# A change to a kernel

A Trainium2 kernel in raw Bass. Each change is traced through the code before it is run; then its result is given, and at the end why.

## The inputs

From the reference program:

~~~python
kernel_name = 'mk_gnn_preln_d4_gnn_r8_3448a7'
~~~

The reference program's inputs, by name, type and shape:

~~~text
x: float32 [12500, 16]
src: int32 [412500]
dst: int32 [412500]
edge_attr_16: float32 [412500, 16]
edge_attr_6: float32 [412500, 6]
edge_attr_8: float32 [412500, 8]
edge_type_90: int32 [412500]
edge_weight: float32 [412500]
node_vec1: float32 [12500, 1]
L0_gnn_weight: float32 [16]
L0_gnn_self_loop_weight: float32 []
L1_gnn_W_msg_tp: float32 [16, 8, 16]
L1_gnn_W_msg_lin: float32 [16, 16]
L1_gnn_W_upd_tp: float32 [16, 16, 16]
L1_gnn_W_upd_lin: float32 [16, 16]
L2_gnn_Ws: float32 [16, 16]
L2_gnn_Wa: float32 [1, 48]
L2_gnn_weight: float32 [30, 16, 16]
L2_gnn_w_comp: float32 [90, 30]
L3_gnn_kW1: float32 [6, 128]
L3_gnn_kb1: float32 [128]
L3_gnn_kW2: float32 [128, 128]
L3_gnn_kb2: float32 [128]
L3_gnn_kW3: float32 [128, 256]
L3_gnn_kb3: float32 [256]
L3_gnn_root_W: float32 [4, 16, 16]
L3_gnn_root_b: float32 [4, 16]
~~~

## The kernel

This version passes the check below. Parts that the changes do not touch are left out, as marked.

~~~python
from contextlib import ExitStack, contextmanager
import numpy as np
import concourse.bass as bass
from concourse import mybir
F32 = mybir.dt.float32
I32 = mybir.dt.int32
BF16 = mybir.dt.bfloat16
F16 = mybir.dt.float16
F8 = mybir.dt.float8e4
ALU = mybir.AluOpType
ACT = mybir.ActivationFunctionType
AX = mybir.AxisListType.X
P = 128
N = 12500
E = 412500
D = 16
NQ = -(-N // P)
NP_ = P * NQ
C = 16
G = 4
GROUPS = C // G
HALVES = 2
RING = 4
T = -(-E // (P * C * HALVES)) * C * HALVES
EP = P * T
TURNS = T // (C * HALVES)
DD = D * D
CHUNKS = T // C
CE = C * P
GE = G * P
RELS = 90
BASES = 30
KDIM = 128
EDIM = 6
# ... lines 35 to 40 left out
RCOLS = RANGE // BANK
KT = -(-RANGE // P)
PIECES = 3
LAST = RANGE - (KT - 1) * P
QUARTERS = ((0, 1, 2), (3, 4, 5), (6, 7, 8), (9, 10, 11, 12))
# ... lines 46 to 51 stand in the diff
class Chain:
    def __init__(self, eng, sem, base=0):
        self.eng, self.sem, self.base, self.n = eng, sem, base, 0
    def step(self, ins):
        ins.then_inc(self.sem, 1)
        self.n += 1
        self.eng.wait_ge(self.sem, self.base + self.n)
# ... lines 59 to 61 left out
def phase(nc, *names):
    sems = [nc.alloc_semaphore(unique(nc, n)) for n in names]
    with nc.Block() as block:
        yield (block, *sems)
    nc.clear_and_free_semaphores(sems)
    nc.all_engine_barrier()
# ... lines 68 to 70 left out
def bcast(ap, axis, n):
    v = ap.unsqueeze(axis)
    return v.broadcast_to([n if k == axis else s for k, s in enumerate(v.shape)])
def build(nc, a, out):
    with ExitStack() as ctx:
        def sb(name, shape, dt=F32, where=ctx):
            return where.enter_context(nc.sbuf_tensor(unique(nc, name), shape, dt))
        def ps(name, shape, where, dt=F32):
            return where.enter_context(nc.psum_tensor(unique(nc, name), shape, dt))
        def dram(name, shape, dt=F32):
            return nc.dram_tensor(name, shape, dt).ap()
        table16 = dram("table16", (NP_, D))
        table32 = dram("table32", (NP_, 2 * D))
        sums16 = dram("sums16", (EP + P, D))
# ... lines 85 to 96 stand in the diff
        tmp = sb("tmp", [P, NQ * D])
        rows = sb("rows", [P, NQ * 2 * D])
        x3, h3, tmp3 = (v[:, :].rearrange("p (q f) -> p q f", f=D) for v in (x, h, tmp))
        rows3 = rows[:, :].rearrange("p (q f) -> p q f", f=2 * D)
        stat = sb("stat", [P, 4, NQ])
        cont = sb("cont", [P, T])
        contz = sb("contz", [P, T])
# ... lines 104 to 116 left out
        lanes = sb("lanes", [P, KT])
# ... lines 118 to 123 left out
        zero_b = sb("zero_b", [P, 512], BF16)
# ... lines 125 to 142 left out
        SB = dict(locals())
# ... lines 144 to 248 left out
    c.step(dve.scalar_tensor_tensor(out=rest, in0=whole, scalar=-float(base), in1=key, op0=ALU.mult, op1=ALU.add))
    c.step(dve.tensor_scalar(t_f, rest, 0.0, None, ALU.is_lt))
    c.step(dve.tensor_tensor(whole, whole, t_f, ALU.subtract))
    c.step(dve.scalar_tensor_tensor(out=rest, in0=t_f, scalar=float(base), in1=rest, op0=ALU.mult, op1=ALU.add))
    c.step(dve.tensor_scalar(t_f, rest, float(base), None, ALU.is_ge))
    c.step(dve.tensor_tensor(whole, whole, t_f, ALU.add))
    c.step(dve.scalar_tensor_tensor(out=rest, in0=t_f, scalar=-float(base), in1=rest, op0=ALU.mult, op1=ALU.add))
def destinations(nc, a, SB):
    cont, contz, joins = SB["cont"], SB["contz"], SB["joins"]
    with ExitStack() as ctx:
        ti = ctx.enter_context(nc.sbuf_tensor(unique(nc, "ends_i32"), [P, T], I32))
        tmp = ctx.enter_context(nc.sbuf_tensor(unique(nc, "ends_tmp"), [P, T], F32))
        tf = ctx.enter_context(nc.sbuf_tensor(unique(nc, "ends_f32"), [P, T], F32))
# ... lines 262 to 313 left out
def source_places(nc, a, SB):
    with ExitStack() as ctx:
        ti = ctx.enter_context(nc.sbuf_tensor(unique(nc, "starts_i32"), [P, T], I32))
        tf = ctx.enter_context(nc.sbuf_tensor(unique(nc, "starts_f32"), [P, T], F32))
        tmp = ctx.enter_context(nc.sbuf_tensor(unique(nc, "starts_tmp"), [P, T], F32))
        with phase(nc, "loaded", "dve_step") as (block, loaded, dve_step):
            @block.sync
            def _(sp):
                sp.dma_start(ti[:, :], a["src"]).then_inc(loaded, 16)
            @block.vector
            def _(dve):
                c = Chain(dve, dve_step)
                dve.wait_ge(loaded, 16)
                c.step(dve.tensor_copy(tf[:, :], ti[:, :]))
                split_index(dve, c, tf[:, :], RANGE, SB["srange"][:, :], SB["splace"][:, :], ti[:, :], tmp[:, :])
def source_rows(nc, a, SB):
    with ExitStack() as ctx:
        def sb(name, shape, dt):
# ... lines 332 to 340 stand in the diff
                sp.dma_start(types_i[:, :], a["edge_type_90"].rearrange("(p t) -> p t", p=P)).then_inc(types_in, 16)
# ... lines 342 to 350 stand in the diff
                c = Chain(dve, dve_step)
                dve.wait_ge(loaded, 16)
                c.step(dve.tensor_copy(key[:, :], ti[:, :]))
# ... lines 354 to 361 stand in the diff
        comp = ctx.enter_context(nc.sbuf_tensor(unique(nc, "comp"), [BASES, RELS], F32))
        made = ctx.enter_context(nc.sbuf_tensor(unique(nc, "rel_made"), [RELS, D, D], F32))
        back = ctx.enter_context(nc.sbuf_tensor(unique(nc, "rel_back"), [RELS, D, D], F32))
# ... lines 365 to 367 left out
        p_rel = ctx.enter_context(nc.psum_tensor(unique(nc, "p_rel"), [RELS, DD], F32))
# ... lines 369 to 371 left out
        with phase(nc, "loaded", "rep_made", "pe_done", "copied", "stored", "reloaded", "dve_step") as (
                block, loaded, rep_made, pe_done, copied, stored, reloaded, dve_step):
            @block.sync
            def _(sp):
                sp.dma_start(basis[:, :, :], a["rel_basis"]).then_inc(loaded, 16)
                sp.dma_start(comp[:, :], a["rel_comp"]).then_inc(loaded, 16)
                sp.dma_start(ws[:, :], a["L2_gnn_Ws"]).then_inc(loaded, 16)
                sp.dma_start(wa[:, :], a["wa_cols"]).then_inc(loaded, 16)
                sp.wait_ge(copied, 1)
                sp.dma_start(SB["rel_flat"].rearrange("(i r o) -> r i o", i=D, r=RELS), made[:, :, :]).then_inc(stored, 16)
# ... lines 382 to 384 left out
            def _(pe):
                pe.wait_ge(loaded, 64)
# ... lines 387 to 393 left out
            def _(dve):
                dve.wait_ge(loaded, 64)
# ... lines 396 to 455 left out
def gather_chunk(pool, dst, width, table, idx, done, tiles=C):
    for j in range(tiles):
        pool.indirect_dma_start(
            out=dst[:, j * width:(j + 1) * width], out_offset=None, in_=table,
            in_offset=bass.IndirectOffsetOnAxis(ap=idx[:, j:j + 1], axis=0)).then_inc(done, 16)
def edge_pass(nc, a, SB, kind, table):
    W = 32 if kind == "relational" else 16
    F = 32 if kind == "relational" else 16
    X = {"weighted": 4, "relational": 4, "kernel_net": 0, "kernel_kept": 4}[kind]
    FW = D + 1 if kind == "relational" else D
    fold = SB["fold_rel"] if kind == "relational" else SB["fold"]
    XH = -(-X // 4)
    XC = X * P // max(XH, 1)
    J0 = C - X
    AHEAD = 1 if kind == "relational" else 2
    XE = X * P
    copies = kind != "kernel_net"
    sums = SB["sums32"] if F == 32 else SB["sums16"]
    sums_v = sums[0:EP, :].rearrange("(p t) f -> p (t f)", p=P)
    cont, contz = SB["cont"], SB["contz"]
    tail = SB["agg"]
    with ExitStack() as ctx:
        def sb(name, shape, dt=F32):
# ... lines 479 to 494 stand in the diff
            in_row = [ps(f"in_row{k}", [P, 512])[:, 0:X * FW] for k in range(HALVES)]
# ... lines 496 to 502 stand in the diff
        if kind != "weighted":
            prod = sb("prod", [P, 2, G * DD])
        if kind == "kernel_kept":
            rows_p = [ps(f"rows_p{k}", [P, 512])[:, 0:J0 * W] for k in range(HALVES)]
            w_in = sb("w_in", [P, HALVES, GROUPS, G * DD])
        elif kind != "weighted":
            wmat = [ps(f"wmat{k}", [P, G * DD]) for k in range(2)]
        if kind == "relational":
            types = sb("types", [RELS, HALVES, CE], F16)
            onehot = sb("onehot", [RELS, HALVES, CE], BF16)
            attr = sb("attr", [P, HALVES, C * D])
# ... lines 514 to 516 left out
        if kind == "kernel_net":
            attr = sb("attr", [EDIM, HALVES, CE])
            h1p = [ps(f"h1p{k}", [P, GE]) for k in range(2)]
            h2p = [ps(f"h2p{k}", [P, GE]) for k in range(2)]
# ... lines 521 to 540 stand in the diff
                def load_whole():
                    for t in range(KT - 1):
                        sp.dma_start(whole[:, t, :].rearrange("r (o f) -> r o f", o=OWNERS), table_v[t * P:(t + 1) * P, :, :]).then_inc(S["whole_in"], 16)
                    sp.wait_ge(S["whole_clear"], 1)
# ... lines 545 to 616 stand in the diff
                    if at is None or at >= RING:
                        if kind == "kernel_kept":
# ... lines 619 to 625 stand in the diff
            @block.tensor
            def _(pe):
                def in_place_sums(b, quarters):
                    for q in quarters:
                        for t in QUARTERS[q]:
                            for s in range(PIECES if t < KT - 1 else 1):
                                for h in range(XH):
                                    mm = pe.matmul(in_place[b][:, h, :], tparts[:, s, t, :], place_hot[:, b, t, h * XC:(h + 1) * XC],
                                                   start=(t == 0 and s == 0), stop=(t == KT - 1))
                        if q == 3:
                            mm.then_inc(S["in_place_made"], 1)
                def in_row_sums(k, b):
                    pe.wait_ge(S["fetched"], k + 1)
                    pe.wait_ge(S["picked_made"], k + 2)
                    for j in range(X):
                        mm = pe.matmul(in_row[b][:, j * FW:(j + 1) * FW], picked[:, j * P:(j + 1) * P], fold[:, :], start=True, stop=True)
                    mm.then_inc(S["in_row_made"], 1)
                def fetch_ahead(k, b, at):
                    if at is None or at + 2 < CHUNKS:
                        pe.wait_ge(S["places_hot"], k + 3)
# ... lines 646 to 655 left out
                if X:
                    pe.wait_ge(S["parts_made"], 1)
# ... lines 658 to 723 left out
            def _(act):
# ... lines 725 to 743 left out
                    turns(act, turn)
                    return
                def spread_mask(k, b, first):
# ... lines 747 to 801 stand in the diff
                if X:
                    dve.memset(whole[:, KT - 1, :], 0.0).then_inc(S["whole_clear"], 1)
                dve.memset(run[:, 1, :, :], 0.0).then_inc(S["run_cleared"], 1)
                dve.wait_ge(S["run_cleared"], 1)
                if kind != "weighted":
                    dve.sem_inc(w_used, 2)
                if kind == "kernel_net":
                    for n in ("h1_ready", "h2_ready", "h2_made", "w_made", "w_copied"):
                        dve.sem_inc(S[n], 2)
                def hot_relations(k, i, b, at):
                    dve.wait_ge(attr_in[b], (i + 1) * 32)
                    if at is None or at >= HALVES:
                        dve.wait_ge(w_made, (k - 1) * GROUPS)
                    dve.tensor_scalar(onehot[:, b, :], types[:, b, :], SB["iota_col"][0:RELS, 0:1], None, ALU.is_equal).then_inc(S["hot_made"], 1)
                def hot_places(i, b, first):
                    k = i * HALVES + b
                    if not first:
                        dve.wait_ge(S["hot_used"], i * HALVES + (b - 1))
                    for j in range(C):
                        t = bass.ds(k * C + j, 1)
# ... lines 822 to 834 stand in the diff
                    dve.wait_ge(S["in_row_made"], k + 1)
                    c.step(dve.tensor_copy(rows_x[:, :, 0:FW], in_row[b].rearrange("p (j f) -> p j f", f=FW)))
                    dve.sem_inc(S["fetched"], 1)
                def chunk(k, r, q, at):
                    i, b = q * (RING // HALVES) + r // HALVES, r % HALVES
# ... lines 840 to 855 stand in the diff
                        if kind == "relational":
                            dve.wait_ge(attr_in[b], (i + 1) * 32)
                            av = attr[:, b, :].rearrange("p (j f) -> p j f", f=D)
                            c.step(dve.tensor_tensor(eprod[:, :].rearrange("p (j f) -> p j f", f=D), av, bcast(SB["wvec"][:, D:2 * D], 1, C), ALU.mult))
                            c.step(dve.tensor_reduce(esum[:, :], eprod[:, :].rearrange("p (j f) -> p j f", f=D), AX, ALU.add))
                        if kind == "kernel_kept":
                            dve.wait_ge(S["rows_made"], k + 1)
                        else:
                            dve.wait_ge(got_in[r], (q + 1) * (16 * J0))
# ... lines 865 to 871 stand in the diff
                                else:
                                    dve.wait_ge(S["in_row_made"], k + 1)
                                    rows_g = in_row[b].rearrange("p (j f) -> p j f", f=FW)
# ... lines 875 to 883 stand in the diff
                                w = wcopy[:, g, :]
                                rows_g = rows_v[:, g * G:(g + 1) * G, 0:D]
                            else:
                                dve.wait_ge(w_made, s0 + g + 1)
                                w = wmat[g % 2][:, :]
                                rows_g = rows_v[:, g * G:(g + 1) * G, 0:D]
                            dve.tensor_tensor(
                                prod[:, g % 2, :].rearrange("p (j o i) -> p j o i", j=G, o=D),
                                w.rearrange("p (j o i) -> p j o i", j=G, o=D),
                                bcast(rows_g, 2, D), ALU.mult).then_inc(w_used, 1)
                        def reduce(g):
                            dve.wait_ge(w_used, s0 + g + 1 + 2)
# ... lines 896 to 909 left out
                        if kind == "kernel_kept":
                            dve.sem_inc(S["rows_read"], 1)
                            dve.sem_inc(S["fetched"], 1)
                    if kind == "relational":
                        dve.sem_inc(got_used[r], 1)
                        c.step(dve.tensor_tensor(msg[:, b, D:2 * D, :], msg[:, b, 0:D, :], bcast(emix[:, :], 1, D), ALU.mult))
                    if kind == "kernel_net":
                        dve.sem_inc(got_used[r], 1)
                    if kind != "weighted":
                        dve.sem_inc(attr_used[b], 1)
# ... lines 920 to 922 left out
                    if copies:
                        dve.wait_ge(S["mask_made"], k + 1)
                        if not first:
                            dve.wait_ge(out_made, k - 1)
                    c.step(dve.tensor_tensor_scan(
                        run[:, b, :, :].rearrange("p f j -> p (f j)"), mask[:, b, :, :].rearrange("p f j -> p (f j)"),
                        msg[:, b, :, :].rearrange("p f j -> p (f j)"), 0.0, ALU.mult, ALU.add))
# ... lines 930 to 940 stand in the diff
                    dve.wait_ge(S["whole_in"], 16 * (KT - 1 + PIECES))
                    c = Chain(dve, S["whole_step"])
                    c.step(dve.tensor_scalar(whole[:, :, :], whole[:, :, :], 1.0 / HOT_IS, None, ALU.mult))
                    c.step(dve.tensor_copy(tparts[:, 0, :, :], whole[:, :, :]))
                    for s in range(1, PIECES):
                        c.step(dve.tensor_tensor(whole[:, :, :], whole[:, :, :], tparts[:, s - 1, :, :], ALU.subtract))
                        c.step(dve.tensor_copy(tparts[:, s, :, :], whole[:, :, :]))
                    for s in range(1, PIECES):
# ... lines 949 to 954 stand in the diff
                    dve.sem_inc(S["picked_made"], 1)
# ... lines 956 to 961 stand in the diff
                    dve.wait_ge(S["hot_used"], TURNS * HALVES)
                    dve.tensor_copy(SB["inv_deg"][:, :], hist[:, :])
def node_slots(nc, SB):
    deg, node_at, stat = SB["inv_deg"], SB["node_at"], SB["stat"]
    incl, has, t2 = stat[:, 0, :], stat[:, 1, :], stat[:, 2, :]
    with ExitStack() as ctx:
# ... lines 968 to 970 left out
        with phase(nc, "scanned", "offset", "dve_step") as (block, scanned, offset, dve_step):
            @block.tensor
            def _(pe):
                pe.wait_ge(scanned, 1)
                pe.matmul(off[:, :], SB["upper"][:, :], incl[:, NQ - 1:NQ], start=True, stop=True).then_inc(offset, 1)
            @block.vector
            def _(dve):
# ... lines 978 to 981 left out
                dve.tensor_tensor_scan(incl, ones[:, :], deg[:, :], 0.0, ALU.mult, ALU.add).then_inc(scanned, 1)
# ... lines 983 to 994 left out
def collect(nc, SB, sums, F, depth=None):
# ... lines 996 to 1075 left out
def rows_unsorted(nc, a, SB, table):
# ... lines 1077 to 1080 left out
    with ExitStack() as ctx:
        def sb(name, shape, dt=F32):
            return ctx.enter_context(nc.sbuf_tensor(unique(nc, name), shape, dt))
# ... lines 1084 to 1086 left out
        key = sb("key", [P, GE])
        own = sb("own", [P, GE])
# ... lines 1089 to 1096 left out
        with phase(nc, "zeroed", "table_in", "key_in", "hot_made", "placed", "picked_made", "rows_made", "found_made", "stored", "dve_step") as (
# ... lines 1098 to 1133 left out
            def _(dve):
                def turn(k, first):
# ... lines 1136 to 1139 left out
                    for t in range(KT):
                        ins = dve.tensor_scalar(hot[:, t, :], place[:, :], SB["lanes"][:, t:t + 1], None, ALU.is_equal)
# ... lines 1142 to 1160 left out
def edge_pass_scatter(nc, a, SB):
    SPLITS = 3
    clear_added(nc, SB)
    with ExitStack() as late:
        result = SB["rows"][:, 0:RANGE]
        ctx = late.enter_context(ExitStack())
        def sb(name, shape, dt=F32):
            return ctx.enter_context(nc.sbuf_tensor(unique(nc, name), shape, dt))
        cont, contz = SB["cont"], SB["contz"]
        starts_v = SB["starts"][0:EP, :].rearrange("(p t) f -> p (t f)", p=P)
        attr = sb("attr", [P, HALVES, CE])
# ... lines 1172 to 1184 left out
        before = agg_b[:, HALVES * ADDED * P:(HALVES + 1) * ADDED * P].rearrange("p (y q) -> p y q", y=ADDED)
# ... lines 1186 to 1190 left out
        key = sb("key", [P, ADDED])
# ... lines 1192 to 1198 left out
        with ExitStack() as pctx:
            acc = [pctx.enter_context(nc.psum_tensor(unique(nc, f"acc{k}"), [P, 512], F32)) for k in range(BANK)]
            xrep = [pctx.enter_context(nc.psum_tensor(unique(nc, f"xrep{k}"), [P, GE], F32)) for k in range(2)]
            msg = pctx.enter_context(nc.psum_tensor(unique(nc, "msg"), [P, 512], F32))
# ... lines 1203 to 1205 left out
            with phase(nc, *names) as (block, *sems):
                S = dict(zip(names, sems))
                attr_in, st_in, src_in = ([S[f"{n}0"], S[f"{n}1"]] for n in ("attr_in", "st_in", "src_in"))
# ... lines 1209 to 1344 left out
                def _(dve):
# ... lines 1346 to 1380 left out
                    def spread_out(k, b, c, at):
# ... lines 1382 to 1385 left out
                        for s in range(SPLITS):
                            ins = dve.tensor_tensor(
# ... lines 1388 to 1520 left out
def sum_unsorted(nc, a, SB, sums, F):
# ... lines 1522 to 1526 left out
    with ExitStack() as ctx:
        def sb(name, shape, dt=F32):
            return ctx.enter_context(nc.sbuf_tensor(unique(nc, name), shape, dt))
        result = sb("result", [P, RANGE])
        keys_i = sb("keys_i", [P, C], I32)
        msg = sb("msg", [P, C, D])
        key = sb("key", [P, C])
# ... lines 1534 to 1543 left out
        acc = [ctx.enter_context(nc.psum_tensor(unique(nc, f"acc{k}"), [P, 512], F32)) for k in range(BANK)]
        tp = [ctx.enter_context(nc.psum_tensor(unique(nc, f"tp{k}"), [P, 512], F32)) for k in range(2)]
        with phase(nc, "loaded", "spread_made", "hot_made", "hot_used", "dve_step", "summed", "turned_p", "turned_s", "stored", "back") as (
# ... lines 1547 to 1552 left out
            def _(sp):
                def part_sums(part):
                    def load(k, first):
                        if part or not first:
                            sp.wait_ge(hot_used, (part * CHUNKS + k) * C)
                        src = sums[0:EP, :].rearrange("(p t) f -> p t f", p=P)
# ... lines 1559 to 1599 left out
            def _(dve):
                def part_sums(part):
                    def prepare(k, first):
# ... lines 1603 to 1607 left out
                        for o in range(OWNERS):
                            ins = dve.tensor_scalar(owner[:, o, :], owner_f[:, :], float(o), None, ALU.is_equal)
# ... lines 1610 to 1615 left out
                        for s in range(SPLITS):
                            ins = dve.tensor_tensor(
# ... lines 1618 to 1632 left out
                    for c in range(BANK):
                        ins = dve.tensor_copy(result[:, c * RCOLS:(c + 1) * RCOLS], acc[c][:, 0:RCOLS])
# ... lines 1635 to 1644 left out
def node_update_1(nc, SB):
# ... lines 1646 to 1649 left out
    with ExitStack() as ctx:
# ... lines 1651 to 1659 left out
        with phase(nc, "turned", "turn_taken", "mapped", "map_taken", "w_made", "w_used", "reduced", "silu_made",
# ... lines 1661 to 1698 left out
            def _(dve):
# ... lines 1700 to 1706 left out
                for n in range(BLOCKS):
# ... lines 1708 to 1711 left out
                    for half in range(-(-places // 4)):
                        m = min(4, places - 4 * half)
                        ins = dve.tensor_tensor(
# ... lines 1715 to 1782 left out
def finish(nc, SB, out):
# ... lines 1784 to 1786 left out
    with phase(nc, "made", "stored") as (block, made, stored):
        @block.vector
        def _(dve):
            dve.tensor_tensor(tmp[:, :], x[:, :], h[:, :], ALU.add).then_inc(made, 1)
        @block.sync
        def _(sp):
            sp.wait_ge(made, 1)
# ... lines 1794 to 1796 left out
def layout(inputs):
# ... lines 1798 to 1803 left out
    def lanes():
        rows = np.arange(P)[:, None] + P * np.arange(KT)[None, :]
        rows[:, KT - 1] = np.where(np.arange(P) < PIECES * LAST, (KT - 1) * P + np.arange(P) % LAST, -1)
        return rows.astype(np.float32)
    out = {
# ... lines 1809 to 1811 left out
        "edge_weight": edges(a["edge_weight"]),
        "edge_attr_16": edges(a["edge_attr_16"]).reshape(P, T * D),
        "edge_attr_8": across(a["edge_attr_8"]),
        "edge_attr_6": across(a["edge_attr_6"]),
        "edge_type_90": np.ascontiguousarray(edges(a["edge_type_90"]).T).reshape(EP),
        "L0_gnn_weight": a["L0_gnn_weight"],
# ... lines 1818 to 1824 stand in the diff
        "src_row": np.ascontiguousarray(edges(a["src"], N).T).reshape(P, T),
        "L1_gnn_W_msg_lin": a["L1_gnn_W_msg_lin"],
        "w_upd": a["L1_gnn_W_upd_tp"].transpose(1, 2, 0).reshape(D, DD),
        "L1_gnn_W_upd_lin": a["L1_gnn_W_upd_lin"],
        "L2_gnn_Ws": a["L2_gnn_Ws"],
        "wa_cols": a["L2_gnn_Wa"].reshape(3, D).T,
# ... lines 1831 to 1854 left out
~~~

## The check

Each version is built for the chip and then run in the instruction-level simulator with its race detector on. The run must end, and the outputs must be finite and agree with the reference within bounds. A version can fail by a data race, a semaphore race, a deadlock, NaN or inf, wrong values, a read of memory that it has not written, or a refusal by the build. The simulator fills memory that was never written with NaN and refuses most reads of bytes that still belong to an earlier tile.

## Change 1, to the kernel above

~~~diff
--- before.py
+++ after.py
@@ -46,6 +46,7 @@
 PLACE_SHIFT = 2.0 ** -12
 HOT_SLOPE = 2.0 ** 22
 HOT_IS = 2.0 ** -5
+FETCH = 4 * P
 ADDED = 10
 HOT = C - ADDED
 BLOCKS = -(-NQ // 8)
@@ -85,12 +86,13 @@
         sums32 = dram("sums32", (EP + P, 2 * D))
         scattered = dram("scattered", (NP_, D))
         added = [dram(f"added{y}", (NP_ + P, D)) for y in range(ADDED)]
-        place_row = dram("place_row", (EP + 2 * CE,))
-        range_row = dram("range_row", (EP + 2 * CE,), F16)
+        place_row = dram("place_row", (CHUNKS, CE), F16)
+        range_row = dram("range_row", (CHUNKS, CE), F16)
+        fetch_row = dram("fetch_row", (CHUNKS + RING, 2 * FETCH), F16)
         starts = dram("starts", (EP + NP_, D))
         rel_flat = dram("rel_flat", (D * RELS * D,))
         type_row = dram("type_row", (EP,), F16)
-        kept = [dram(f"kept{b}", (TURNS * GROUPS, P, G * DD)) for b in range(HALVES)]
+        kept = [dram(f"kept{b}", (TURNS * GROUPS // 2, P, 2 * G * DD)) for b in range(HALVES)]
         x = sb("x", [P, NQ * D])
         h = sb("h", [P, NQ * D])
         agg = sb("agg", [P, NQ * 2 * D])
@@ -332,9 +334,9 @@
             return ctx.enter_context(nc.sbuf_tensor(unique(nc, name), shape, dt))
         ti, tf = sb("rows_i", [P, T], I32), sb("rows_t", [P, T], F32)
         key, own = sb("rows_key", [P, T], F32), sb("rows_own", [P, T], F32)
-        place32, range16 = sb("place32", [P, T], F32), sb("range16", [P, T], F16)
+        place16, range16 = tf[:, 0:T // 2].bitcast(F16), tf[:, T // 2:T].bitcast(F16)
         types_i, types16 = sb("types_i", [P, T], I32), sb("types16", [P, T], F16)
-        with phase(nc, "loaded", "types_in", "types_made", "made", "stored", "dve_step") as (block, loaded, types_in, types_made, made, stored, dve_step):
+        with phase(nc, "loaded", "types_in", "types_made", "made", "rowed", "stored", "dve_step") as (block, loaded, types_in, types_made, made, rowed, stored, dve_step):
             @block.sync
             def _(sp):
                 sp.dma_start(ti[:, :], a["src_row"]).then_inc(loaded, 16)
@@ -342,9 +344,13 @@
                 sp.wait_ge(types_made, 1)
                 sp.dma_start(SB["type_row"].rearrange("(p t) -> p t", p=P), types16[:, :]).then_inc(stored, 16)
                 sp.wait_ge(made, 1)
-                for row, v in ((SB["place_row"], place32), (SB["range_row"], range16)):
-                    sp.dma_start(row[0:EP].rearrange("(p t) -> p t", p=P), v[:, :]).then_inc(stored, 16)
-                    sp.dma_start(row[EP:EP + 2 * CE].rearrange("(p t) -> p t", p=P), v[:, 0:2 * C]).then_inc(stored, 16)
+                for row, v in ((SB["place_row"], place16), (SB["range_row"], range16)):
+                    sp.dma_start(row.rearrange("k e -> (k e)").rearrange("(p t) -> p t", p=P), v).then_inc(rowed, 16)
+                sp.wait_ge(rowed, 32)
+                for n, row in enumerate((SB["place_row"], SB["range_row"])):
+                    at = slice(n * FETCH, (n + 1) * FETCH)
+                    sp.dma_start(SB["fetch_row"][0:CHUNKS, at], row[:, CE - FETCH:CE]).then_inc(stored, 16)
+                    sp.dma_start(SB["fetch_row"][CHUNKS:CHUNKS + RING, at], row[0:RING, CE - FETCH:CE]).then_inc(stored, 16)
                 sp.wait_ge(stored, 80)
             @block.vector
             def _(dve):
@@ -354,8 +360,8 @@
                 dve.wait_ge(types_in, 16)
                 dve.tensor_copy(types16[:, :], types_i[:, :]).then_inc(types_made, 1)
                 split_index(dve, c, key[:, :], RANGE, own[:, :], key[:, :], ti[:, :], tf[:, :])
-                c.step(dve.tensor_scalar(place32[:, :], key[:, :], PLACE_SHIFT, None, ALU.add))
-                dve.tensor_copy(range16[:, :], own[:, :]).then_inc(made, 1)
+                c.step(dve.tensor_copy(place16, key[:, :]))
+                dve.tensor_copy(range16, own[:, :]).then_inc(made, 1)
 def relation_weights(nc, a, SB):
     with ExitStack() as ctx:
         basis = ctx.enter_context(nc.sbuf_tensor(unique(nc, "basis"), [BASES, D, D], F32))
@@ -479,16 +485,16 @@
             return ctx.enter_context(nc.sbuf_tensor(unique(nc, name), shape, dt))
         def ps(name, shape):
             return ctx.enter_context(nc.psum_tensor(unique(nc, name), shape, F32))
+        src_at = sb("src_at", [P, T], I32)
         idx = sb("idx", [P, RING, C], I32)
         got = sb("got", [P, RING, C * W])
         msg = sb("msg", [P, HALVES, F, C])
         mask = sb("mask", [P, HALVES, F, C])
         run = sb("run", [P, HALVES, F, C])
-        outb = sb("outb", [P, HALVES, C, F])
+        outb = sb("outb", [P, RING, C, F])
         if X:
             tparts = sb("tparts", [P, PIECES, KT, P], BF16)
-            place_b = sb("place_b", [P, HALVES, XE])
-            range_b = sb("range_b", [P, HALVES, XE], F16)
+            fetch_b = sb("fetch_b", [P, RING, 2 * FETCH], F16)
             place_hot = sb("place_hot", [P, HALVES, KT, XE], F8)
             picked = sb("picked", [P, XE])
             in_place = [ps(f"in_place{k}", [P, XH * 512])[:, :].rearrange("p (h e) -> p h e", h=XH)[:, :, 0:XC] for k in range(HALVES)]
@@ -496,7 +502,7 @@
             whole = SB["rows"][:, 0:KT * P].rearrange("p (t c) -> p t c", t=KT)
             table_v = table.rearrange("(o r) f -> r o f", o=OWNERS)[:, :, 0:D]
         if kind == "weighted":
-            attr = sb("attr", [P, HALVES, C])
+            weights = sb("weights", [P, T])
             hist = ps("hist", [P, 512])[:, 0:NQ]
             ohp = sb("ohp", [P, HALVES, C, P], BF16)
             ohq = sb("ohq", [P, HALVES, C, NQ], BF16)
@@ -521,20 +527,20 @@
             h1 = sb("h1", [KDIM, 2, GE])
             h2 = sb("h2", [KDIM, 2, GE])
             wcopy = sb("wcopy", [P, GROUPS, G * DD])
-        names = ["idx_in0", "idx_in1", "idx_in2", "idx_in3", "got_in0", "got_in1", "got_in2", "got_in3",
+        names = ["weights_in", "first_in", "src_in", "idx_made", "got_in0", "got_in1", "got_in2", "got_in3",
                  "got_used0", "got_used1", "got_used2", "got_used3", "attr_in0", "attr_in1",
                  "attr_used0", "attr_used1", "w_made", "w_used", "h1_made", "h1_ready", "h2_made", "h2_ready",
                  "hot_made", "hot_used", "out_made", "stored0", "stored1", "dve_step", "run_cleared", "turn_open",
-                 "place_in0", "place_in1", "range_in0", "range_in1", "places_hot", "in_place_made", "picked_made", "in_row_made", "fetched",
-                 "kept0", "kept1", "kept2", "kept3", "mask_made", "scanned", "cleared", "w_copied", "rows_made", "rows_read", "whole_clear", "whole_in", "whole_step", "parts_made",
-                 "w_in0", "w_in1", "w_in2", "w_in3", "w_in4", "w_in5", "w_in6", "w_in7"]
+                 "row_in0", "row_in1", "row_in2", "row_in3", "places_hot", "in_place_made", "picked_made", "in_row_made", "fetched",
+                 "kept0", "kept1", "mask_made", "scanned", "cleared", "w_copied", "rows_made", "rows_read", "whole_clear", "whole_in", "whole_step", "parts_made",
+                 "w_in0", "w_in1", "w_in2", "w_in3"]
         with phase(nc, *names) as (block, *sems):
             S = dict(zip(names, sems))
-            idx_in, got_in, got_used = ([S[f"{n}{r}"] for r in range(RING)] for n in ("idx_in", "got_in", "got_used"))
-            attr_in, attr_used, stored, place_in, range_in = (
-                [S[f"{n}0"], S[f"{n}1"]] for n in ("attr_in", "attr_used", "stored", "place_in", "range_in"))
-            kept_out = [S[f"kept{n}"] for n in range(GROUPS)]
-            w_landed = [S[f"w_in{n}"] for n in range(HALVES * GROUPS)]
+            got_in, got_used, row_in = ([S[f"{n}{r}"] for r in range(RING)] for n in ("got_in", "got_used", "row_in"))
+            attr_in, attr_used, stored = (
+                [S[f"{n}0"], S[f"{n}1"]] for n in ("attr_in", "attr_used", "stored"))
+            kept_out = [S[f"kept{n}"] for n in range(GROUPS // 2)]
+            w_landed = [S[f"w_in{n}"] for n in range(HALVES * GROUPS // 2)]
             w_made, w_used, dve_step, out_made = S["w_made"], S["w_used"], S["dve_step"], S["out_made"]
             @block.sync
             def _(sp):
@@ -545,72 +551,57 @@
                     for s in range(PIECES):
                         sp.dma_start(whole[s * LAST:(s + 1) * LAST, KT - 1, :].rearrange("r (o f) -> r o f", o=OWNERS),
                                      table_v[(KT - 1) * P:RANGE, :, :]).then_inc(S["whole_in"], 16)
-                def load_idx(k, r, q, at):
-                    if at is None or at >= RING:
-                        sp.wait_ge(got_in[r], q * (16 * J0))
-                    sp.dma_start(idx[:, r, :], a["src"][:, bass.ts(k, C)]).then_inc(idx_in[r], 16)
                 def load(k, r, q, at):
                     i, b = q * (RING // HALVES) + r // HALVES, r % HALVES
                     first = at is not None and at < HALVES
-                    if at is None or at + 2 < CHUNKS:
-                        load_idx(k + 2, (r + 2) % RING, q + (r + 2) // RING, None if at is None else at + 2)
                     if not first:
-                        if kind != "kernel_kept":
+                        if kind in ("relational", "kernel_net"):
                             sp.wait_ge(attr_used[b], i)
-                    if kind == "weighted":
-                        sp.dma_start(attr[:, b, :], a["edge_weight"][:, bass.ts(k, C)]).then_inc(attr_in[b], 16)
                     if kind == "relational":
                         sp.dma_start(attr[:, b, :], a["edge_attr_16"][:, bass.ts(k, C * D)]).then_inc(attr_in[b], 16)
                         sp.dma_start(types[:, b, :], SB["type_row"][bass.ts(k, CE)].partition_broadcast(RELS)).then_inc(attr_in[b], 16)
                     if kind == "kernel_net":
                         sp.dma_start(attr[:, b, :], a["edge_attr_6"][:, bass.ts(k, CE)]).then_inc(attr_in[b], 16)
                     if kind == "kernel_kept":
-                        for g in range(GROUPS):
+                        for h in range(GROUPS // 2):
                             if not first:
-                                sp.wait_ge(w_used, (i - 1) * 8 + (4 * b + g + 3))
-                            sp.dma_start(w_in[:, b, g, :], SB["kept"][b][bass.ds(i * GROUPS + g, 1), :, :].rearrange("k p w -> (k p) w")).then_inc(w_landed[b * GROUPS + g], 16)
-                    if X and (at is None or at + AHEAD < CHUNKS):
-                        sp.wait_ge(S["places_hot"], k + AHEAD)
-                        sp.wait_ge(S["picked_made"], k + AHEAD)
-                        if at is None or at + AHEAD + 1 < CHUNKS:
-                            load_places(k + AHEAD + 1, (b + AHEAD + 1) % HALVES)
-                        load_ranges(k + AHEAD, (b + AHEAD) % HALVES)
+                                sp.wait_ge(w_used, (i - 1) * 8 + (4 * b + 2 * h + 4))
+                            sp.dma_start(w_in[:, b, 2 * h:2 * h + 2, :].rearrange("p g w -> p (g w)"),
+                                         SB["kept"][b][bass.ds(i * (GROUPS // 2) + h, 1), :, :].rearrange("k p w -> (k p) w")).then_inc(w_landed[b * 2 + h], 16)
+                    if X and (at is None or at + RING < CHUNKS):
+                        sp.wait_ge(S["picked_made"], k + 2)
+                        load_rows(k + RING, r)
                     if kind == "kernel_net" and (at is None or at >= 1):
                         keep(k - 1, 1 - b, i + b - 1)
-                    if not first:
-                        store(k - HALVES, b)
+                    if r % HALVES and (at is None or at >= RING - 1):
+                        store(k - 3, 1 - r // HALVES)
                 def keep(k, b, i):
-                    for g in range(GROUPS):
-                        sp.wait_ge(S["w_copied"], k * GROUPS + g + 3)
-                        sp.dma_start(SB["kept"][b][bass.ds(i * GROUPS + g, 1), :, :].rearrange("k p w -> (k p) w"),
-                                     wcopy[:, g, :]).then_inc(kept_out[g], 16)
-                def load_places(k, b):
-                    sp.dma_start(place_b[:, b, :], SB["place_row"][bass.ds(k * CE + J0 * P, XE)].partition_broadcast(P)).then_inc(place_in[b], 16)
-                def load_ranges(k, b):
-                    sp.dma_start(range_b[:, b, :], SB["range_row"][bass.ds(k * CE + J0 * P, XE)].partition_broadcast(P)).then_inc(range_in[b], 16)
-                def store(k, b):
-                    sp.wait_ge(out_made, k + 1)
-                    sp.dma_start(sums_v[:, bass.ts(k, C * F)], outb[:, b, :, :].rearrange("p j f -> p (j f)")).then_inc(stored[b], 16)
-                for k in range(2):
-                    load_idx(k, k, 0, k)
+                    for h in range(GROUPS // 2):
+                        sp.wait_ge(S["w_copied"], k * GROUPS + 2 * h + 4)
+                        sp.dma_start(SB["kept"][b][bass.ds(i * (GROUPS // 2) + h, 1), :, :].rearrange("k p w -> (k p) w"),
+                                     wcopy[:, 2 * h:2 * h + 2, :].rearrange("p g w -> p (g w)")).then_inc(kept_out[h], 16)
+                def load_rows(k, r):
+                    sp.dma_start(fetch_b[:, r, :], SB["fetch_row"][bass.ds(k, 1), :].rearrange("k e -> (k e)").partition_broadcast(P)).then_inc(row_in[r], 16)
+                def store(k, pair):
+                    sp.wait_ge(out_made, k + 2)
+                    sp.dma_start(sums_v[:, bass.ds(k * (C * F), HALVES * C * F)],
+                                 outb[:, pair * HALVES:(pair + 1) * HALVES, :, :].rearrange("p r j f -> p (r j f)")).then_inc(stored[pair], 16)
+                sp.dma_start(src_at[:, 0:HALVES * C], a["src"][:, 0:HALVES * C]).then_inc(S["first_in"], 16)
+                sp.dma_start(src_at[:, HALVES * C:T], a["src"][:, HALVES * C:T]).then_inc(S["src_in"], 16)
+                if kind == "weighted":
+                    sp.dma_start(weights[:, :], a["edge_weight"]).then_inc(S["weights_in"], 16)
                 if X:
-                    load_places(0, 0)
-                    load_places(1, 1)
-                    for k in range(AHEAD):
-                        load_ranges(k, k)
+                    for r in range(RING):
+                        load_rows(r, r)
                     load_whole()
-                    if AHEAD == 2:
-                        sp.wait_ge(S["places_hot"], 1)
-                        load_places(2, 0)
                 rounds(sp, load)
                 if kind == "kernel_net":
                     keep(CHUNKS - 1, 1, TURNS - 1)
-                    for g in range(GROUPS):
-                        sp.wait_ge(kept_out[g], CHUNKS * 16)
-                for b in range(HALVES):
-                    store(CHUNKS - HALVES + b, b)
-                for b in range(HALVES):
-                    sp.wait_ge(stored[b], 16 * TURNS)
+                    for h in range(GROUPS // 2):
+                        sp.wait_ge(kept_out[h], CHUNKS * 16)
+                store(CHUNKS - HALVES, (TURNS - 1) % HALVES)
+                for pair in range(HALVES):
+                    sp.wait_ge(stored[pair], 16 * ((TURNS + 1 - pair) // HALVES))
             @block.gpsimd
             def _(pool):
                 def chunk(k, r, q, at):
@@ -619,7 +610,7 @@
                             pool.wait_ge(S["rows_made"], k - RING + 1)
                         else:
                             pool.wait_ge(got_used[r], q)
-                    pool.wait_ge(idx_in[r], (q + 1) * 16)
+                    pool.wait_ge(S["idx_made"], k + 1)
                     pool.sem_inc(S["turn_open"], 1)
                     gather_chunk(pool, got[:, r, :], W, table, idx[:, r, :], got_in[r], J0)
                 rounds(pool, chunk)
@@ -747,55 +738,53 @@
                     if not first:
                         act.wait_ge(S["scanned"], k - 1)
                     act.activation(mask[:, b, :, :], bcast(contz[:, bass.ts(k, C)], 1, F), ACT.Copy).then_inc(S["mask_made"], 1)
-                def clear_starts(k):
-                    if kind == "weighted":
-                        act.dma_start(SB["starts"][0:EP, :].rearrange("(p t) f -> p (t f)", p=P)[:, bass.ts(k, C * D)],
-                                      SB["zero_b"][:, :].bitcast(F32)).then_inc(S["cleared"], 16)
-                def turn_out(k, b, i, first):
-                    clear_starts(k)
+                def turn_out(k, b, r, q, first):
                     act.wait_ge(S["scanned"], k + 1)
                     if not first:
-                        act.wait_ge(stored[b], i * 16)
-                    act.activation(outb[:, b, :, :].rearrange("p j f -> p f j"), run[:, b, :, :], ACT.Copy).then_inc(out_made, 1)
+                        act.wait_ge(stored[r // HALVES], q * 16)
+                    act.activation(outb[:, r, :, :].rearrange("p j f -> p f j"), run[:, b, :, :], ACT.Copy).then_inc(out_made, 1)
                 def rows_over(k, b, r, q, first):
                     act.wait_ge(got_in[r], (q + 1) * (16 * J0))
                     if not first:
                         act.wait_ge(S["rows_read"], k - 1)
                     act.activation(rows_p[b], got[:, r, 0:J0 * W], ACT.Copy).then_inc(S["rows_made"], 1)
-                def hot_waits(k, b, turn_no, first=False):
-                    act.wait_ge(place_in[b], turn_no * 16 + 16)
+                def hot_waits(k, r, q, first=False):
+                    act.wait_ge(row_in[r], q * 16 + 16)
                     if not first:
                         act.wait_ge(S["in_place_made"], k - 1)
-                def hot_rows(b):
+                def hot_rows(b, r):
                     for t in range(KT):
-                        ins = act.activation(place_hot[:, b, t, :], place_b[:, b, :], ACT.Abs_reciprocal_sqrt,
+                        ins = act.activation(place_hot[:, b, t, :], fetch_b[:, r, 0:XE], ACT.Abs_reciprocal_sqrt,
                                              bias=SB["far_lanes"][:, t:t + 1], scale=HOT_SLOPE, saturate=False)
                     ins.then_inc(S["places_hot"], 1)
                 def chunk(k, r, q, at):
                     i, b = q * (RING // HALVES) + r // HALVES, r % HALVES
-                    b_hot = (b + AHEAD + 1) % HALVES
+                    r_hot = (r + AHEAD + 1) % RING
                     more = at is None or at + AHEAD + 1 < CHUNKS
                     if more:
-                        hot_waits(k + AHEAD + 1, b_hot, i + (b + AHEAD + 1) // HALVES)
+                        hot_waits(k + AHEAD + 1, r_hot, q + (r + AHEAD + 1) // RING)
                     if at is None or at + 1 < CHUNKS:
                         spread_mask(k + 1, 1 - b, at == 0)
                     if more:
-                        hot_rows(b_hot)
+                        hot_rows(r_hot % HALVES, r_hot)
                     if kind == "kernel_kept" and (at is None or at + 1 < CHUNKS):
                         rows_over(k + 1, 1 - b, (r + 1) % RING, q + (r + 1) // RING, at == 0)
-                    turn_out(k, b, i, at is not None and at < HALVES)
+                    turn_out(k, b, r, q, at is not None and at < RING)
+                if kind == "weighted":
+                    act.dma_start(SB["starts"][0:EP, :].rearrange("(p n t) f -> p n (t f)", p=P, n=CHUNKS),
+                                  bcast(SB["zero_b"][:, :].bitcast(F32), 1, CHUNKS)).then_inc(S["cleared"], 16)
                 for b in range(HALVES):
                     hot_waits(b, b, 0, True)
-                    hot_rows(b)
+                    hot_rows(b, b)
                 spread_mask(0, 0, True)
                 if kind == "kernel_kept":
                     rows_over(0, 0, 0, 0, True)
                 if AHEAD == 2:
-                    hot_waits(2, 0, 1)
-                    hot_rows(0)
+                    hot_waits(2, 2, 0)
+                    hot_rows(0, 2)
                 rounds(act, chunk)
                 if kind == "weighted":
-                    act.wait_ge(S["cleared"], CHUNKS * 16)
+                    act.wait_ge(S["cleared"], 16)
             @block.vector
             def _(dve):
                 early = 2
@@ -822,13 +811,16 @@
                         dve.tensor_scalar(ohp[:, b, j, :], SB["iota_b"][:, :], SB["srange"][:, t], None, ALU.is_equal)
                         ins = dve.tensor_scalar(ohq[:, b, j, :], SB["iota_b"][:, 0:NQ], SB["splace"][:, t], None, ALU.is_equal)
                     ins.then_inc(S["hot_made"], 1)
-                def pick(k, b, turn_no, first=False):
+                def next_idx(k, r, q, at):
+                    if at is None or at >= RING:
+                        dve.wait_ge(got_in[r], q * (16 * J0))
+                    dve.tensor_copy(idx[:, r, :], src_at[:, bass.ts(k, C)]).then_inc(S["idx_made"], 1)
+                def pick(k, b, r, first=False):
                     dve.wait_ge(S["in_place_made"], k + 1)
-                    dve.wait_ge(range_in[b], turn_no * 16 + 16)
                     if not first:
                         dve.wait_ge(S["in_row_made"], k)
                     dve.scalar_tensor_tensor(out=picked[:, :].rearrange("p (h e) -> p h e", h=XH),
-                                             in0=range_b[:, b, :].rearrange("p (h e) -> p h e", h=XH), scalar=SB["range_col"][:, 0:1],
+                                             in0=fetch_b[:, r, FETCH:2 * FETCH].rearrange("p (h e) -> p h e", h=XH), scalar=SB["range_col"][:, 0:1],
                                              in1=in_place[b], op0=ALU.is_equal, op1=ALU.mult).then_inc(S["picked_made"], 1)
                 def fetch(k, b, r, c):
                     rows_x = got[:, r, J0 * W:C * W].rearrange("p (j f) -> p j f", f=W)
@@ -840,16 +832,16 @@
                     first = at is not None and at < HALVES
                     c = Chain(dve, dve_step, base=k * per_chunk)
                     rows_v = got[:, r, :].rearrange("p (j f) -> p j f", f=W)
+                    if at is None or at + 2 < CHUNKS:
+                        next_idx(k + 2, (r + 2) % RING, q + (r + 2) // RING, None if at is None else at + 2)
                     if X and AHEAD == 2 and (at is None or at + 1 < CHUNKS):
-                        pick(k + 1, 1 - b, i + b)
+                        pick(k + 1, 1 - b, (r + 1) % RING)
                     if kind == "weighted":
                         hot_places(i, b, first)
                         fetch(k, b, r, c)
                         dve.wait_ge(got_in[r], (q + 1) * (16 * J0))
-                        dve.wait_ge(attr_in[b], (i + 1) * 16)
-                        c.step(dve.tensor_tensor(msg[:, b, :, :], rows_v.rearrange("p j f -> p f j"), bcast(attr[:, b, :], 1, F), ALU.mult))
+                        c.step(dve.tensor_tensor(msg[:, b, :, :], rows_v.rearrange("p j f -> p f j"), bcast(weights[:, bass.ts(k, C)], 1, F), ALU.mult))
                         dve.sem_inc(got_used[r], 1)
-                        dve.sem_inc(attr_used[b], 1)
                     else:
                         if kind == "kernel_net":
                             c.step(dve.tensor_copy(mask[:, b, :, :], bcast(contz[:, bass.ts(k, C)], 1, F)))
@@ -865,7 +857,7 @@
                         s0 = i * HALVES * GROUPS + b * GROUPS
                         def product(g):
                             if kind == "kernel_kept":
-                                dve.wait_ge(w_landed[b * GROUPS + g], i * 16 + 16)
+                                dve.wait_ge(w_landed[b * 2 + g // 2], i * 16 + 16)
                                 w = w_in[:, b, g, :]
                                 if g < GROUPS - 1:
                                     rows_g = rows_p[b].rearrange("p (j f) -> p j f", f=W)[:, g * G:(g + 1) * G, :]
@@ -875,9 +867,9 @@
                             elif kind == "kernel_net":
                                 dve.wait_ge(w_made, s0 + g + 1 + early)
                                 if not first:
-                                    dve.wait_ge(kept_out[g], i * 32 + 16 * b)
+                                    dve.wait_ge(kept_out[g // 2], i * 32 + 16 * b)
                                 elif b:
-                                    dve.wait_ge(kept_out[g], 16)
+                                    dve.wait_ge(kept_out[g // 2], 16)
                                 dve.tensor_tensor(wcopy[:, g, :].rearrange("p (j d) -> p j d", j=G), wmat[g % 2][:, :].rearrange("p (j d) -> p j d", j=G),
                                                   bcast(SB["b3"][:, :], 1, G), ALU.add).then_inc(S["w_copied"], 1)
                                 dve.wait_ge(S["w_copied"], s0 + g + 1 + early)
@@ -930,11 +922,11 @@
                     if copies:
                         dve.sem_inc(S["scanned"], 1)
                     else:
-                        if not first:
-                            dve.wait_ge(stored[b], i * 16)
-                        dve.tensor_copy(outb[:, b, :, :].rearrange("p j f -> p f j"), run[:, b, :, :]).then_inc(out_made, 1)
+                        if at is None or at >= RING:
+                            dve.wait_ge(stored[r // HALVES], q * 16)
+                        dve.tensor_copy(outb[:, r, :, :].rearrange("p j f -> p f j"), run[:, b, :, :]).then_inc(out_made, 1)
                     if X and AHEAD == 1 and (at is None or at + 1 < CHUNKS):
-                        pick(k + 1, 1 - b, i + b)
+                        pick(k + 1, 1 - b, (r + 1) % RING)
                     assert c.n == per_chunk, c.n
                 per_chunk = {"weighted": 4, "relational": 11, "kernel_net": 7, "kernel_kept": 6}[kind]
                 def split_table():
@@ -949,6 +941,9 @@
                         r = slice(s * LAST, (s + 1) * LAST)
                         ins = dve.tensor_copy(tparts[r, 0, KT - 1, :], tparts[r, s, KT - 1, :])
                     ins.then_inc(S["parts_made"], 1)
+                dve.wait_ge(S["first_in"], 16)
+                for k in range(HALVES):
+                    next_idx(k, k, 0, k)
                 if X:
                     split_table()
                     dve.sem_inc(S["fetched"], 2)
@@ -956,6 +951,9 @@
                     pick(0, 0, 0, first=True)
                 if kind == "relational":
                     hot_relations(0, 0, 0, 0)
+                dve.wait_ge(S["src_in"], 16)
+                if kind == "weighted":
+                    dve.wait_ge(S["weights_in"], 16)
                 rounds(dve, chunk)
                 dve.tensor_copy(tail[:, 0:F], run[:, HALVES - 1, :, C - 1:C].rearrange("p f j -> p (f j)"))
                 if kind == "weighted":
@@ -1818,7 +1816,7 @@
         "L0_gnn_self_loop_weight": a["L0_gnn_self_loop_weight"].reshape(1),
         "w_msg": a["L1_gnn_W_msg_tp"].reshape(P, D),
         "const_lanes": lanes(),
-        "const_far_lanes": -lanes() * np.float32(HOT_SLOPE),
+        "const_far_lanes": ((PLACE_SHIFT - lanes()) * HOT_SLOPE).astype(np.float32),
         "const_range_col": (np.arange(P)[:, None] // D).astype(np.float32),
         "const_fold": (np.arange(P)[:, None] % D == np.arange(D)[None, :]).astype(np.float32),
         "dst_row": np.ascontiguousarray(edges(a["dst"], N).T).reshape(P, T),
~~~

### Trace

1. The diff, in its order.
 - `FETCH = 4 * P` is 512.
 - DRAM: `place_row` and `range_row` become (CHUNKS, CE) F16, `fetch_row` (CHUNKS + RING, 1024) is new, and `kept` holds pairs of groups.
 - `source_rows`: `place16` and `range16` lie over `tf`; there is a `rowed` semaphore and DRAM-to-DRAM copies into `fetch_row`.
 - `edge_pass` buffers: `src_at`, four-slot `outb`, four-slot `fetch_b`, whole `weights`.
 - Semaphores: `idx_made`, `first_in`, `src_in`, `weights_in`, `row_in0..3`; fewer `kept` and `w_in`.
 - SP: paired stores, paired keeps, rows loaded RING ahead, no per-chunk index loads. Pool: waits on `idx_made`.
 - ACT: `outb` by r, hot rows from F16, one clearing DMA.
 - DVE: `next_idx`, `pick` by r, paired waits.
 - Host: the shift moves into `const_far_lanes`.

2. Sizes. 412500/4096 rounds up to 101, so T = 3232, TURNS = 101, CHUNKS = 202, CE = 2048 and EP = 413696 = 202·2048. J0·P = 1536 = CE − FETCH where X = 4, so the copied columns are the ones fetched before.

3. Does `place16` overwrite `tf` while `split_index` reads it? Its last step reads `t_f` under `c.step`, which waits. The `place16` copy is also a step and follows. `made` comes from the later `range16` copy, so both are complete. `rowed` reaches 32 from two DMAs before the DRAM copies read the rows. `stored` gets one type DMA and four fetch DMAs, 80. Closed.

4. Is F16 exact, and does the one-hot survive? QUARTERS ends at 12, so KT = 13 and places stay at or below 1663, under 2048. An equal lane gives 2^-12·2^22 = 2^10, whose inverse root is 2^-5 = `HOT_IS`. A lane off by one gives about 2^-11, which F8 rounds to zero. The bias needs 11 + 12 bits, so F32 holds it. A lane of −1 never matches. Closed.

5. Index flow. `first_in` covers columns 0 to 31, chunks 0 and 1. `src_in` is awaited before `rounds`. Chunk k writes chunk k+2's slot after `dve.wait_ge(got_in[r], q * (16 * J0))`, the gather of k−2 complete. Pool waits `idx_made` ≥ k+1. DVE chunk k−2 already depended on that gather, so there is no cycle. The I32 copy keeps node numbers near 12500 exact.

6. Stores. At k = 3, `store(0, 0)` waits `out_made` ≥ 2; at k = 5, r = 1, `store(2, 1)` takes slots 2 and 3; at k = 201, `store(198, 1)`; then `store(200, 0)`. Pair 0 gets 51 stores and pair 1 gets 50, which match (102)//2 and 101//2. `turn_out` of chunk 4q+2 needs the store issued in SP chunk 4q+1, whose waits ask only for earlier chunks. `kernel_net` has DVE chunk 4q+2 wait for the same store, preceded by `keep(4q)`, which is also earlier. Closed.

7. Keeps and kept loads. `w_copied` starts at 2; group 2h+1 of chunk k brings it to 4k+2h+4, the value waited for. Chunk k awaits `kept_out[g // 2]` ≥ 16k before rewriting `wcopy`. For `w_in`, `w_used` at (i−1)·8+4b+2h+4 is group 2h+1 of the earlier use. `w_landed[b * 2 + g // 2]` indexes four semaphores. Closed.

8. Row slots inside the loop. `load_rows(k + RING, r)` follows `picked_made` ≥ k+2. That counter starts with one `sem_inc`, so k+2 means `pick(k)` is complete. `pick(k)` waits `in_place_made` ≥ k+1, which follows PE reading `place_hot`, which follows ACT reading `fetch_b`. So both halves are free. `pick` lost its own range wait, but one DMA brings both halves and ACT awaited it. SP chunk k needs `pick(k)`, made in DVE chunk k−1, so no cycle forms. `pick` reads one PSUM tensor, which is legal.

9. Clearing `starts`: [128, 202, 256] against `zero_b` as [128, 202, 256] with a middle step of 0. The source may repeat. Sixteen on `cleared` is awaited. `weights` is read only after `weights_in`. Closed.

10. Space. `src_at` adds 12928 B, `weights` 12928 in one pass, `outb` 2048 or 4096, `fetch_b` 2048 net. Allocations in lines 104 to 142 are left out, so a total cannot be formed. It stays an open risk of refusal.

11. The end of the row loads: is every `load_rows` DMA awaited? `rounds` is left out. `at is None` marks its loop body, and `at` is a chunk number elsewhere. With RING = 4 and CHUNKS = 202, whole rounds end at k = 199, leaving 200 and 201. A loop ending at 195 would never index past row 201, so neither the new `CHUNKS + RING` rows nor the old `2 * CE` padding would have a use. The padding, filled with `row[0:RING]`, therefore points to the loop reaching 199.

12. With that, SP at k = 198 issues `load_rows(202, 2)` and at k = 199 `load_rows(203, 3)`. ACT's furthest wait at k = 199 is `hot_waits(k + AHEAD + 1, ...)`: chunk 202 with AHEAD = 2, chunk 201 with AHEAD = 1. At 200 and 201 `more` is false. So nobody waits on `row_in[3]` for row 203, and in the relational pass nobody waits for row 202 either.

13. Did the earlier version have the same loose end? Its furthest place row was k + AHEAD + 1, exactly the one ACT awaited, and its furthest range row was k + AHEAD = 201, awaited by `pick`. Every tail wait there (`kept_out`, `stored`, `cleared`) pairs with its DMAs. The loose end is new.

14. Does anything later order the row-203 DMA? SP goes on to `wait_ge(stored[pair], ...)`, which counts the stores. The Trainium skill's DMA page says completion is not FIFO per issuing engine, and only the full count shows that the data has landed. `phase` then runs `nc.clear_and_free_semaphores(sems)`, and no wait on `row_in3` comes between that DMA's 16 increments and the clear.

15. Weighing. The counting, arithmetic and slot reuse close. The likeliest fault is the unawaited prefetch past CHUNKS, likely met at the end of the first pass with X = 4, as an increment not ordered with the clear. It rests on the unseen extent of `rounds`, to which the padding points. A drain of DMAs at the block's exit would save it, and no printed line shows one. SBUF space is the second risk. The forecast is a semaphore race.

Verdict before the run: it fails with a semaphore race (chance of passing: 41 in 100).

### Result

The version passed the check. It also gave the right result on a Trainium2 chip.

## Why change 1 passed

A near version deadlocked:

~~~text
DeadlockException: Deadlock detected!
simulate(): machine quiescent with 9 timeline(s) still parked — deadlock:
  Core 0: DVE waits for SP, SP waits for DVE.
  The program has branches, so an instruction said to be still to come may never run.
  Core 0: DVE is stuck at I-9541 (TensorScalarPtr, kernel.py:804): attr_in1_8211 (Sem113) is 0 and must be >= 32. SP I-8284 (DMACopy, kernel.py:564) would add 16, but comes 1 instruction after I-8283, where SP is stuck; 9 more instructions would add to it.
[cut]
~~~

From that version to this one:

~~~diff
--- before.py
+++ after.py
@@ -555,7 +555,4 @@
                     i, b = q * (RING // HALVES) + r // HALVES, r % HALVES
                     first = at is not None and at < HALVES
-                    if X and (at is None or at + RING < CHUNKS):
-                        sp.wait_ge(S["picked_made"], k + 2)
-                        load_rows(k + RING, r)
                     if not first:
                         if kind in ("relational", "kernel_net"):
@@ -572,4 +569,7 @@
                             sp.dma_start(w_in[:, b, 2 * h:2 * h + 2, :].rearrange("p g w -> p (g w)"),
                                          SB["kept"][b][bass.ds(i * (GROUPS // 2) + h, 1), :, :].rearrange("k p w -> (k p) w")).then_inc(w_landed[b * 2 + h], 16)
+                    if X and (at is None or at + RING < CHUNKS):
+                        sp.wait_ge(S["picked_made"], k + 2)
+                        load_rows(k + RING, r)
                     if kind == "kernel_net" and (at is None or at >= 1):
                         keep(k - 1, 1 - b, i + b - 1)
~~~

What the near version broke is the order inside SP's `load`. `sp.wait_ge(S["picked_made"], k + 2)` stalls SP until `pick(k)` is complete. It stands after the DMAs that increment `attr_in[b]` for chunk k.

The near version put that wait first. In chunk 1 SP then needs `picked_made` ≥ 3: one initial `sem_inc`, `pick(0)`, `pick(1)`. In the relational pass `pick(1)` comes at the end of DVE chunk 0, under `if X and AHEAD == 1`.

The message shows DVE stuck earlier, at a TensorScalarPtr wanting `attr_in1` ≥ 32 and finding 0. That is likely chunk 1's `hot_relations`, run one chunk ahead; the printed call is only the one for chunk 0. The missing increments were SP's chunk 1 loads, one instruction behind I-8283. That instruction is likely the `load_rows` DMA carrying the wait. DVE waited for SP's attributes, and SP for DVE's pick.

Here chunk 1 issues the attribute and type DMAs first. Both land, DVE passes `hot_relations` and makes `pick(1)`, and SP's wait is met. The rule comes from code and message: a queue must issue what the other engine needs before it waits for that engine.

The trace in hindsight. Steps 11 to 14 led to the wrong verdict. Step 11 took `fetch_row = dram("fetch_row", (CHUNKS + RING, 2 * FETCH), F16)` as evidence that the loop reaches chunk 199 and loads row 203, though it had no printed loop extent.

Padding does not prove use. On that same extent, step 13's furthest earlier row is 202, while the old `EP + 2 * CE` padding already reached 203. Steps 12 to 14 then turned this guess into the verdict. The run reported no such race; whether row 203 is ever loaded, or the block's exit waits for it, stays open.

Step 8 found the right wait but closed it badly: "made in DVE chunk k−1, so no cycle forms". That chunk can itself wait for SP's chunk k, since `hot_relations` waits on `attr_in[b]`. What closes it is the place of `load_rows` after the attribute DMAs, which the step never quoted.

Step 10's risk of refusal did not occur.

To carry over. When a prefetch wait is added to a load queue, check that every DMA the awaited engine needs before that increment is issued above the wait. Do not take padding rows as proof of a loop's extent.
